# Local-attention q/k pipeline: projection, squaring and rotary hand-off, and Vector-engine step order

A Trainium2 kernel in raw Bass, reviewed for correctness before it was run.

## The reference

~~~python
import numpy as np
import jax
import jax.numpy as jnp
def _softmax(x, axis=-1):
    return jax.nn.softmax(x, axis=axis)
def _gelu(x):
    return jax.nn.gelu(x, approximate=True)
def _silu(x):
    return jax.nn.silu(x)
def _sigmoid(x):
    return jax.nn.sigmoid(x)
def _layernorm(x, axis=-1, eps=1e-05):
    m = jnp.mean(x, axis=axis, keepdims=True)
    v = jnp.var(x, axis=axis, keepdims=True)
    return (x - m) / jnp.sqrt(v + eps)
def _scatter_add(tgt, idx, src, axis=0):
    return tgt.at[idx].add(src)
def _segment_sum(src, seg, n):
    return jax.ops.segment_sum(src, seg, n)
kernel_name = 'mk_seq_preln_d1_jaxref_r8_18ed53'
def setup_inputs(seed: int=0):
    np.random.seed(seed)
    _w = jnp.asarray
    def _L0_attn_setup():
        import jax, jax.numpy as jnp
        import numpy as np
        import math
        D_MODEL = 128
        NUM_HEADS = 16
        key = jax.random.key(seed)
        k1, k2, k3 = jax.random.split(key, 3)
        B, S = (2, 256)
        x = jax.random.normal(k1, (B, S, D_MODEL), dtype=jnp.float32)
        W_kqv = jax.random.normal(k2, (D_MODEL, 3 * D_MODEL), dtype=jnp.float32) * (1.0 / math.sqrt(D_MODEL))
        m = jax.random.normal(k3, (NUM_HEADS, 1, 1), dtype=jnp.float32)
        return {'x': x, 'W_kqv': W_kqv, 'm': m}
    _L0_attn_in = _L0_attn_setup()
    def _L0_ffn_setup():
        import jax, jax.numpy as jnp
        import numpy as np
        DIM = 128
        DEPTH = 6
        HEADS = 16
        DIM_HEAD = 64
        WINDOW = 32
        INNER = HEADS * DIM_HEAD
        DIM_INNER = int(DIM * 4 * 2 / 3)
        QK_SCALE = 8.0
        def shift_tokens(t):
            a, s = jnp.split(t, 2, -1)
            s = jnp.pad(s, ((0, 0), (1, 0), (0, 0)))[:, :-1]
            return jnp.concatenate([a, s], -1)
        def l2norm(t):
            return t / jnp.maximum(jnp.linalg.norm(t, axis=-1, keepdims=True), 1e-12)
        def rotate_half(x):
            x1, x2 = jnp.split(x, 2, -1)
            return jnp.concatenate([-x2, x1], -1)
        def rotary_tables(n):
            half = jnp.arange(0, DIM_HEAD, 2, dtype=jnp.float32)
            inv_freq = 1.0 / 10000.0 ** (half / DIM_HEAD)
            t = jnp.arange(n, dtype=jnp.float32)
            freqs = t[:, None] * inv_freq[None, :]
            freqs = jnp.concatenate([freqs, freqs], -1)
            base_scale = (half + 0.4 * DIM_HEAD) / (1.4 * DIM_HEAD)
            power = (t - n // 2) / (WINDOW // 2)
            scale = base_scale[None, :] ** power[:, None]
            scale = jnp.concatenate([scale, scale], -1)
            return (freqs, scale)
        def local_attention(q, k, v):
            b, h, n, d = q.shape
            w = WINDOW
            nw = n // w
            bq = q.reshape(b, h, nw, w, d)
            bk = k.reshape(b, h, nw, w, d)
            bv = v.reshape(b, h, nw, w, d)
            def look(t):
                p = jnp.pad(t, ((0, 0), (0, 0), (1, 0), (0, 0), (0, 0)))
                return jnp.concatenate([p[:, :, :nw], p[:, :, 1:]], axis=3)
            bk2, bv2 = (look(bk), look(bv))
            seq = jnp.arange(n).reshape(nw, w)
            seq_p = jnp.pad(seq, ((1, 0), (0, 0)), constant_values=-1)
            jt = jnp.concatenate([seq_p[:nw], seq_p[1:]], axis=1)
            it = seq[:, :, None]
            jb = jt[:, None, :]
            mask = (it < jb) | (it > jb + w) | (jb == -1)
            sim = jnp.einsum('bhwie,bhwje->bhwij', bq, bk2) * QK_SCALE
            sim = jnp.where(mask, -jnp.finfo(sim.dtype).max, sim)
            attn = jax.nn.softmax(sim, -1)
            out = jnp.einsum('bhwij,bhwje->bhwie', attn, bv2)
            return out.reshape(b, h, n, d)
        def attn_layer(x, Wqkv, qs, ksc, Wo):
            b, n, _ = x.shape
            qkv = x @ Wqkv
            q, k, v = jnp.split(qkv, 3, -1)
            sh = lambda t: t.reshape(b, n, HEADS, DIM_HEAD).transpose(0, 2, 1, 3)
            q, k, v = (sh(q), sh(k), sh(v))
            q = l2norm(q) * qs
            k = l2norm(k) * ksc
            freqs, scale = rotary_tables(n)
            cos, sin = (jnp.cos(freqs), jnp.sin(freqs))
            q = q * cos * scale + rotate_half(q) * sin * scale
            inv = 1.0 / scale
            k = k * cos * inv + rotate_half(k) * sin * inv
            out = local_attention(q, k, v)
            out = out.transpose(0, 2, 1, 3).reshape(b, n, INNER)
            return out @ Wo
        def ffn_layer(x, g, bln, W1, b1, W2, b2):
            mu = x.mean(-1, keepdims=True)
            var = ((x - mu) ** 2).mean(-1, keepdims=True)
            xn = (x - mu) / jnp.sqrt(var + 1e-05) * g + bln
            hg = xn @ W1 + b1
            a, gate = jnp.split(hg, 2, -1)
            return a * jax.nn.gelu(gate, approximate=False) @ W2 + b2
        key = jax.random.key(seed)
        ks = jax.random.split(key, 8)
        B, N = (2, 256)
        init = lambda k, shape: jax.random.normal(k, shape, jnp.float32) * 0.02
        return {'x': jax.random.normal(ks[0], (B, N, DIM), jnp.float32), 'Wqkv': init(ks[1], (DEPTH, DIM, 3 * INNER)), 'q_scale': jnp.ones((DEPTH, DIM_HEAD), jnp.float32), 'k_scale': jnp.ones((DEPTH, DIM_HEAD), jnp.float32), 'Wo': init(ks[2], (DEPTH, INNER, DIM)), 'ln_g': jnp.ones((DEPTH, DIM), jnp.float32), 'ln_b': jnp.zeros((DEPTH, DIM), jnp.float32), 'W1': init(ks[3], (DEPTH, DIM, 2 * DIM_INNER)), 'b1': jnp.zeros((DEPTH, 2 * DIM_INNER), jnp.float32), 'W2': init(ks[4], (DEPTH, DIM_INNER, DIM)), 'b2': jnp.zeros((DEPTH, DIM), jnp.float32)}
    _L0_ffn_in = _L0_ffn_setup()
    _d = {'L0_attn_x': _L0_attn_in['x'], 'L0_attn_W_kqv': _L0_attn_in['W_kqv'], 'L0_attn_m': _L0_attn_in['m'], 'L0_ffn_Wqkv': _L0_ffn_in['Wqkv'], 'L0_ffn_q_scale': _L0_ffn_in['q_scale'], 'L0_ffn_k_scale': _L0_ffn_in['k_scale'], 'L0_ffn_Wo': _L0_ffn_in['Wo'], 'L0_ffn_ln_g': _L0_ffn_in['ln_g'], 'L0_ffn_ln_b': _L0_ffn_in['ln_b'], 'L0_ffn_W1': _L0_ffn_in['W1'], 'L0_ffn_b1': _L0_ffn_in['b1'], 'L0_ffn_W2': _L0_ffn_in['W2'], 'L0_ffn_b2': _L0_ffn_in['b2']}
    _x0 = _d['L0_attn_x']
    _d['L0_attn_x'] = jax.random.normal(jax.random.fold_in(jax.random.key(seed), 1), (4, 512, 128), dtype=_x0.dtype)
    del _x0
    return _d
def reference(L0_attn_x, L0_attn_W_kqv, L0_attn_m, L0_ffn_Wqkv, L0_ffn_q_scale, L0_ffn_k_scale, L0_ffn_Wo, L0_ffn_ln_g, L0_ffn_ln_b, L0_ffn_W1, L0_ffn_b1, L0_ffn_W2, L0_ffn_b2):
    def _L0_attn_ref(x, W_kqv, m):
        import jax, jax.numpy as jnp
        import numpy as np
        import math
        D_MODEL = 128
        NUM_HEADS = 16
        B, S, D = x.shape
        H = NUM_HEADS
        hd = D // H
        scale = math.sqrt(D)
        kqv = x @ W_kqv
        k, q, v = jnp.split(kqv, 3, axis=-1)
        q = q.reshape(B, S, H, hd)
        k = k.reshape(B, S, H, hd)
        v = v.reshape(B, S, H, hd)
        rel = (jnp.arange(S)[None, :] - jnp.arange(S)[:, None]).astype(x.dtype)
        bias = m[None, :, :, :] * rel[None, None, :, :]
        score = jnp.einsum('bqhd,bkhd->bhqk', q, k) / scale + bias
        causal = jnp.tril(jnp.ones((S, S), dtype=bool))
        score = jnp.where(causal[None, None, :, :], score, -jnp.inf)
        attn = jax.nn.softmax(score, axis=-1)
        out = jnp.einsum('bhqk,bkhd->bqhd', attn, v).reshape(B, S, D)
        return out
    def _L0_ffn_ref(x, Wqkv, q_scale, k_scale, Wo, ln_g, ln_b, W1, b1, W2, b2):
        import jax, jax.numpy as jnp
        import numpy as np
        DIM = 128
        DEPTH = 6
        HEADS = 16
        DIM_HEAD = 64
        WINDOW = 32
        INNER = HEADS * DIM_HEAD
        DIM_INNER = int(DIM * 4 * 2 / 3)
        QK_SCALE = 8.0
        def shift_tokens(t):
            a, s = jnp.split(t, 2, -1)
            s = jnp.pad(s, ((0, 0), (1, 0), (0, 0)))[:, :-1]
            return jnp.concatenate([a, s], -1)
        def l2norm(t):
            return t / jnp.maximum(jnp.linalg.norm(t, axis=-1, keepdims=True), 1e-12)
        def rotate_half(x):
            x1, x2 = jnp.split(x, 2, -1)
            return jnp.concatenate([-x2, x1], -1)
        def rotary_tables(n):
            half = jnp.arange(0, DIM_HEAD, 2, dtype=jnp.float32)
            inv_freq = 1.0 / 10000.0 ** (half / DIM_HEAD)
            t = jnp.arange(n, dtype=jnp.float32)
            freqs = t[:, None] * inv_freq[None, :]
            freqs = jnp.concatenate([freqs, freqs], -1)
            base_scale = (half + 0.4 * DIM_HEAD) / (1.4 * DIM_HEAD)
            power = (t - n // 2) / (WINDOW // 2)
            scale = base_scale[None, :] ** power[:, None]
            scale = jnp.concatenate([scale, scale], -1)
            return (freqs, scale)
        def local_attention(q, k, v):
            b, h, n, d = q.shape
            w = WINDOW
            nw = n // w
            bq = q.reshape(b, h, nw, w, d)
            bk = k.reshape(b, h, nw, w, d)
            bv = v.reshape(b, h, nw, w, d)
            def look(t):
                p = jnp.pad(t, ((0, 0), (0, 0), (1, 0), (0, 0), (0, 0)))
                return jnp.concatenate([p[:, :, :nw], p[:, :, 1:]], axis=3)
            bk2, bv2 = (look(bk), look(bv))
            seq = jnp.arange(n).reshape(nw, w)
            seq_p = jnp.pad(seq, ((1, 0), (0, 0)), constant_values=-1)
            jt = jnp.concatenate([seq_p[:nw], seq_p[1:]], axis=1)
            it = seq[:, :, None]
            jb = jt[:, None, :]
            mask = (it < jb) | (it > jb + w) | (jb == -1)
            sim = jnp.einsum('bhwie,bhwje->bhwij', bq, bk2) * QK_SCALE
            sim = jnp.where(mask, -jnp.finfo(sim.dtype).max, sim)
            attn = jax.nn.softmax(sim, -1)
            out = jnp.einsum('bhwij,bhwje->bhwie', attn, bv2)
            return out.reshape(b, h, n, d)
        def attn_layer(x, Wqkv, qs, ksc, Wo):
            b, n, _ = x.shape
            qkv = x @ Wqkv
            q, k, v = jnp.split(qkv, 3, -1)
            sh = lambda t: t.reshape(b, n, HEADS, DIM_HEAD).transpose(0, 2, 1, 3)
            q, k, v = (sh(q), sh(k), sh(v))
            q = l2norm(q) * qs
            k = l2norm(k) * ksc
            freqs, scale = rotary_tables(n)
            cos, sin = (jnp.cos(freqs), jnp.sin(freqs))
            q = q * cos * scale + rotate_half(q) * sin * scale
            inv = 1.0 / scale
            k = k * cos * inv + rotate_half(k) * sin * inv
            out = local_attention(q, k, v)
            out = out.transpose(0, 2, 1, 3).reshape(b, n, INNER)
            return out @ Wo
        def ffn_layer(x, g, bln, W1, b1, W2, b2):
            mu = x.mean(-1, keepdims=True)
            var = ((x - mu) ** 2).mean(-1, keepdims=True)
            xn = (x - mu) / jnp.sqrt(var + 1e-05) * g + bln
            hg = xn @ W1 + b1
            a, gate = jnp.split(hg, 2, -1)
            return a * jax.nn.gelu(gate, approximate=False) @ W2 + b2
        for i in range(DEPTH):
            x = attn_layer(shift_tokens(x), Wqkv[i], q_scale[i], k_scale[i], Wo[i]) + x
            x = ffn_layer(shift_tokens(x), ln_g[i], ln_b[i], W1[i], b1[i], W2[i], b2[i]) + x
        return x
    x = L0_attn_x
    x = x + _L0_attn_ref(_layernorm(x, axis=-1), L0_attn_W_kqv, L0_attn_m)
    x = x + _L0_ffn_ref(_layernorm(x, axis=-1), L0_ffn_Wqkv, L0_ffn_q_scale, L0_ffn_k_scale, L0_ffn_Wo, L0_ffn_ln_g, L0_ffn_ln_b, L0_ffn_W1, L0_ffn_b1, L0_ffn_W2, L0_ffn_b2)
    return x
_drawn_inputs = setup_inputs
def setup_inputs(seed=0):
    import zlib
    import numpy as np
    out = dict(_drawn_inputs(seed))
    spreads = {'L0_ffn_q_scale': (1.0, 0.6),
     'L0_ffn_k_scale': (1.0, 0.6),
     'L0_ffn_ln_g': (1.0, 0.6),
     'L0_ffn_ln_b': (0.0, 0.8),
     'L0_ffn_b1': (0.0, 0.8),
     'L0_ffn_b2': (0.0, 0.1)}
    factors = {'L0_ffn_W1': 3.916, 'L0_ffn_W2': 3.829}
    for name, (base, spread) in spreads.items():
        noise = np.random.default_rng([zlib.crc32(name.encode()), seed]).standard_normal(out[name].shape)
        drawn = base * np.exp(spread * noise) if base else spread * noise
        out[name] = jnp.asarray(drawn.astype(out[name].dtype))
    for name, factor in factors.items():
        out[name] = (out[name] * factor).astype(out[name].dtype)
    return out
~~~

## The kernel before

This version passed the check below.

Parts that the change does not touch are left out, as marked.

~~~python
from contextlib import ExitStack
import numpy as np
import concourse.bass as bass
from concourse import mybir
F32 = mybir.dt.float32
F32R = mybir.dt.float32r
BF16 = mybir.dt.bfloat16
ALU = mybir.AluOpType
ACT = mybir.ActivationFunctionType
AX_X = mybir.AxisListType.X
P = 128
SEQS, TOK, D = 4, 512, 128
CHUNKS = TOK // P
HEADS = 16
GLOBAL_DIM = D // HEADS
GROUP = 4
SLOT = P // GROUP
MAX_ROW = 3 * GLOBAL_DIM + 4
GROUPS = SEQS * GROUP
STEPS = 2 * CHUNKS
WARM_BURST = 10
WARM_STEP = 1
DEPTH = 6
DIM_HEAD = 64
INNER = HEADS * DIM_HEAD
PAIRS = INNER // P
WINDOW = 32
BLOCKS = TOK // WINDOW
QK_SCALE = 8.0
FFN = int(D * 4 * 2 / 3)
FFN_TILES = [(j * P, min(P, FFN - j * P)) for j in range(-(-FFN // P))]
NF = len(FFN_TILES)
BODIES = DEPTH * SEQS
HALVES = 2 * BODIES
LN_EPS = 1e-5
MASKED = -1e30
NORM_SHIFT = 20
NORM_CAP = 1e12
LN_EXP = "natural_log_exp_and_others"
MAX_ROWS = 64
# ... lines 41 to 58 left out
def shape_constants():
# ... lines 60 to 81 left out
    strips = [np.tile(a.reshape(GROUP, SLOT, P).transpose(1, 0, 2).reshape(SLOT, -1), (GROUP, 1))
# ... lines 83 to 107 left out
LOW_Q, LOW_K, SIGN_Q, SIGN_K, M_HI_Q, M_LO_Q, M_HI_K, M_LO_K, C_EPS, C_TINY, C_SHIFT, C_ZERO = range(12)
def build_program(nc, x, w_kqv, m, w_qkv, q_scale, k_scale, w_o, ln_g, ln_b, w_1, b_1, w_2, b_2,
                  rotary, masks, blocks, wide, out):
    with ExitStack() as ctx:
        def sb(name, shape, dt=F32):
            return ctx.enter_context(nc.sbuf_tensor(name, shape, dt))
        def sem(name):
            return ctx.enter_context(nc.semaphore(name))
        ring = [ctx.enter_context(nc.psum_tensor(f"ring{i}", [P, 2, 512], F32)) for i in range(3)]
        bank = [ring[i // 2][:, i % 2, :] for i in range(6)]
        bank += [ctx.enter_context(nc.psum_tensor(f"bank{i}", [P, 512], F32))[:, :] for i in (6, 7)]
        MASKS = 2 * P + P + TOK + 4 * P
# ... lines 120 to 125 left out
        SQUARES = 2 * P + 2 * SLOT
# ... lines 127 to 202 left out
        x_rows = nc.dram_tensor("x_rows", (P, SEQS * TOK), F32, kind="Internal").ap()
        r_rows = nc.dram_tensor("r_rows", (2, 8, TOK), F32, kind="Internal").ap()
        inv_rows = nc.dram_tensor("inv_rows", (2, 2 * 8, TOK // 2), F32, kind="Internal").ap()
# ... lines 206 to 258 left out
        s_xs = sem("xs_ready")
        s_p = sem("qk_projected")
        s_sq = sem("qk_squared")
        s_sin = sem("qk_times_sin")
        s_cos = sem("qk_times_cos")
# ... lines 264 to 308 left out
        O_BANK, TURN_BANK = bank[6], bank[7]
# ... lines 310 to 317 left out
        RING = ring_order()
        PLACE = {step: at for at, step in enumerate(RING)}
# ... lines 320 to 331 left out
        TURNS = turn_order()
        NORMS = [x for x in TURNS if x[0] in "xy"]
        def ring_pair(phase, g, i):
            return ring[PLACE[phase, g, i] % 3]
        F_BANK, N_BANK = bank[6], bank[7]
        HALF = D // 2
# ... lines 338 to 501 left out
        PARAM_LOADS = 8 + 3 + 2 * NF
        CONST_LOADS = 4 + 4
        @block.gpsimd
        def _(pool):
# ... lines 506 to 532 left out
            def shifted_parts(g, s):
                raw, hi, lo = x_shift[:, s % 2, :], xs_parts[:, 2 * (s % 2), :], xs_parts[:, 2 * (s % 2) + 1, :]
                pool.wait_ge(s_xr, 32 * (g + 1))
                if some(g - 1):
                    pool.wait_ge(s_p, PAIRS * (g - 1))
                pool.tensor_tensor(hi, raw, zero.to_broadcast([P, TOK]), ALU.add).then_inc(s_xc, 1)
                pool.wait_ge(s_xc, g + 1)
# ... lines 540 to 555 left out
            def body(l, s, par, first, last):
                g = SEQS * l + s
                for a in range(2):
                    n = 2 * g + a
                    nxt = not (last and s == SEQS - 1 and a == 1)
                    for i in range(4):
                        if nxt:
                            add(4 * n + 4 + i, 1 - a, i)
                        if s == SEQS - 1 and not last:
                            pool.wait_ge(s_p, PAIRS * g + 4 * a + i + 1)
                            split_pair(l + 1, 4 * a + i)
                        if i == 1 and not (first and s == 0 and a == 0):
# ... lines 568 to 603 left out
        def _(pe):
# ... lines 605 to 641 left out
                if grp == 0 and k == 0:
                    pe.wait_ge(a_xte, s + 1)
                if g == 0:
                    pe.wait_ge(a_m, 1)
                pe.matmul(TURN_BANK[:], (wq_pad, wk_pad)[k][:, grp * P:(grp + 1) * P], xn_t[s % 2][:],
                          start=True, stop=True).then_inc(a_proj, 1)
            def scores_by_query(g, i):
                c, pair = divmod(i, 2)
                n = (c + 1) * P
                if i == 0:
                    pe.wait_ge(a_qk, 2 * g + 2)
                ring_free(1, g, i)
                dst = ring_pair(1, g, i)
                for j in range(2):
                    rows = slice(SLOT * (2 * pair + j), SLOT * (2 * pair + j + 1))
                    pe.matmul(dst[:, j, 0:n], qa[rows, g % GROUP, c * P:(c + 1) * P], ka[g % GROUP][rows, 0:n],
                              start=True, stop=False)
                for b in reversed(range(GROUP)):
                    for j in range(2):
                        rows = slice(SLOT * (2 * pair + j), SLOT * (2 * pair + j + 1))
                        mm = pe.matmul(dst[:, j, n - P + SLOT * b:n], eye_rows[rows, b, :], causal_rows[rows, b, SLOT * b:P],
                                       start=False, stop=(b == 0))
                mm.then_inc(a_s1, 1)
            def turn_max_rows(g):
                turn_bank_free("max", g)
                pe.wait_ge(a_max, STEPS * (g + 1))
                for c in range(CHUNKS):
                    mm = pe.transpose(TURN_BANK[:, c * P:(c + 1) * P], row_max[:, g % 2, c, :], eye)
                mm.then_inc(a_tn, 1)
            def scores_by_key(g, i):
                c, pair = divmod(i, 2)
                n = TOK - c * P
                if i == 0:
                    pe.wait_ge(a_qm, g + 1)
                ring_free(2, g, i)
                dst = ring_pair(2, g, i)
                for j in range(2):
                    rows = slice(SLOT * (2 * pair + j), SLOT * (2 * pair + j + 1))
                    pe.matmul(dst[:, j, 0:n], ka[g % GROUP][rows, c * P:(c + 1) * P], qa[rows, g % GROUP, c * P:TOK],
                              start=True, stop=False)
                for b in range(GROUP):
                    for j in range(2):
                        rows = slice(SLOT * (2 * pair + j), SLOT * (2 * pair + j + 1))
                        mm = pe.matmul(dst[:, j, 0:SLOT * (b + 1)], eye_rows[rows, b, :],
                                       causal_turned_rows[rows, b, 0:SLOT * (b + 1)],
                                       start=False, stop=(b == GROUP - 1))
                mm.then_inc(a_s2, 1)
            def attend_global(g, c):
                s, grp = divmod(g, GROUP)
                pe.wait_ge(a_exp, STEPS * g + 2 * c + 2)
                if c == 0:
                    if g > 0:
                        pe.wait_ge(a_og, g)
                    pe.wait_ge(a_ve, s + 1)
                n = TOK - c * P
                for r in range(GROUP):
                    h = GROUP * grp + r
                    mm = pe.matmul(O_BANK[SLOT * r:SLOT * (r + 1), c * P:TOK], v_slots[s % 2][c][:, h * SLOT:(h + 1) * SLOT],
                                   pt_glob[:, (CHUNKS * g + c) % 3, r, 0:n], start=(c == 0), stop=(c == CHUNKS - 1),
                                   skip_group_check=True)
                mm.then_inc(a_o, 1)
            def turn_group(g):
                turn_bank_free("out", g)
                pe.wait_ge(a_og, g + 1)
                for c in range(CHUNKS):
                    mm = pe.transpose(TURN_BANK[:, c * P:(c + 1) * P], o_group[:, c * P:(c + 1) * P], eye)
                mm.then_inc(a_ot, 1)
            turn_x("x", 0)
            project_group(0, 0)
            project_group(0, 1)
            project_values(0)
            for g in range(GROUPS + 2):
                s, grp = divmod(g, GROUP)
                new, old, last = g < GROUPS, 0 < g <= GROUPS, g > 1
                if new:
                    scores_by_query(g, 0)
                if last:
                    attend_global(g - 2, 3)
                if old:
                    turn_max_rows(g - 1)
                if new:
                    scores_by_query(g, 1)
                if g + 1 < GROUPS:
                    project_group(g + 1, 0)
                if new:
                    scores_by_query(g, 2)
                if old:
                    scores_by_key(g - 1, 0)
                if last:
                    turn_group(g - 2)
                for i in range(3, STEPS):
                    if i == 5 and g + 1 < GROUPS:
                        project_group(g + 1, 1)
                    if new:
                        scores_by_query(g, i)
                    if old:
                        scores_by_key(g - 1, i - 2)
                    if old and i == 5:
                        attend_global(g - 1, 0)
                    if old and i == 7:
                        attend_global(g - 1, 1)
                    if i == 5 and ("x", s + 1) in TURNS and grp == 1:
                        turn_x("x", s + 1)
                    if i == 5 and ("v", s + 1) in TURNS and grp == 2:
                        project_values(s + 1)
                    if i == 7 and s > 0 and grp == 2:
                        turn_x("y", s - 1)
                if old:
                    scores_by_key(g - 1, 6)
                    scores_by_key(g - 1, 7)
                    attend_global(g - 1, 2)
            turn_x("y", SEQS - 1)
            def project(g, a, par, i):
                m = 8 * g + 4 * a + i
                pair = 4 * a + i
                pe.wait_ge(s_w, PAIRS * (g // SEQS) + pair + 1)
                if pair == 0:
                    pe.wait_ge(s_xs, g + 1)
                if some(m):
                    pe.wait_ge(s_cos, m)
                xs = (xs_parts[:, 2 * par, :], xs_parts[:, 2 * par + 1, :])
                for k in range(2):
                    mm = three(bank[k][:], (w_hi[:, k, pair, :], w_lo[:, k, pair, :]), xs)
                mm.then_inc(s_p, 1)
            def norm2(n, c):
                pe.wait_ge(s_sq, 4 * n + 2 * c + 2)
                if c == 0:
                    pe.wait_ge(s_ve, 4 * n + 2)
                else:
                    pe.wait_ge(s_ve, 4 * n + 4)
                for t in range(4):
                    mm = pe.matmul(N_BANK[SLOT * t:SLOT * (t + 1), :], in_head, sq[:, t // 2, t % 2, :],
                                   start=True, stop=True)
                mm.then_inc(s_n2, 1)
            def value_tile(g, a, par, t):
                n = 2 * g + a
                if t == 0:
                    pe.wait_ge(s_wv, 16 * (2 * (g // SEQS) + a + 1))
                    if isinstance(n, int) and n == 1:
                        pe.wait_ge(s_ln, 2)
                    elif some(n - 1):
                        pe.wait_ge(s_lns, n - 1)
                elif t == 1:
                    pe.wait_ge(s_ve, 4 * n + 1)
                elif t == 2:
                    if some(n):
                        pe.wait_ge(s_nm, n)
                    else:
                        pe.wait_ge(s_ln, 1)
                else:
                    pe.wait_ge(s_ve, 4 * n + 3)
                for j in range(4):
                    for pair in range(GROUP):
                        at = WINDOW * (4 * t + j)
                        mm = pe.matmul(N_BANK[SLOT * pair:SLOT * (pair + 1), j * P:(j + 1) * P],
                                       x_shift[:, par, at:at + WINDOW], wv_sb[:, 4 * a + pair, :], start=True, stop=True)
                mm.then_inc(s_v, 1)
            def max_scores(n, a, u):
                if u == 0:
                    pe.wait_ge(s_fin, 2 * n + 2)
                if some(n):
                    pe.wait_ge(s_oe, 2 * n - 1 + u)
                dst = ring[1 + u]
                for h in range(2):
                    pe.matmul(dst[:, h, :], eye16, query_mask.unsqueeze(1).to_broadcast([P, 2, 2 * P]),
                              start=True, stop=False, skip_group_check=True)
                for pair in range(2):
                    for i in range(CHUNKS):
                        for c in range(4):
                            for h in range(2):
                                rows = slice(DIM_HEAD * h, DIM_HEAD * (h + 1))
                                w = 4 * i + c
                                skip = WINDOW if w == 0 else 0
                                at = pair * 2 * P + i * 2 * WINDOW
                                q0, k0 = 2 * WINDOW * w + 1, 2 * WINDOW * (w - 1) + 1 + 2 * skip
                                mm = pe.matmul(dst[SLOT * c:SLOT * (c + 1), h, at + skip:at + 2 * WINDOW],
                                               rot16[rows, a, 2 * u + pair, 0, q0:q0 + 2 * WINDOW - 1:2],
                                               rot16[rows, a, 2 * u + pair, 1, k0:k0 + 2 * (2 * WINDOW - skip) - 1:2],
                                               start=False, stop=(pair == 1 and i == CHUNKS - 1), skip_group_check=True)
                mm.then_inc(s_s, 1)
            def turn_max(n, last):
                pe.wait_ge(s_mx, 2 * n + 2)
                if not last:
                    pe.wait_ge(s_ln, 2 * n + 3)
                else:
                    pe.wait_ge(s_lns, n)
                for i in range(CHUNKS):
                    mm = pe.matmul(N_BANK[MAX_ROWS:MAX_ROWS + 8, i * P:(i + 1) * P],
                                   neg_max[:, i:i + 29:CHUNKS], eye16, start=True, stop=True)
                mm.then_inc(s_tm, 1)
            def turned_scores(n, a, e):
                if e == 0:
                    pe.wait_ge(s_nm, n + 1)
                dst = ring[1 + e]
                for h in range(2):
                    pe.matmul(dst[:, h, :], pick[e][h], key_rows[0:MAX_ROWS + 8, :], start=True, stop=False,
                              skip_group_check=True)
                for j in range(e, BLOCKS, 2):
                    at, wide_ = WINDOW * j, queries(j, e)
                    for pair in range(GROUP):
                        for h in range(2):
                            rows = slice(DIM_HEAD * h, DIM_HEAD * (h + 1))
                            mm = pe.matmul(dst[SLOT * pair:SLOT * (pair + 1), h, at:at + wide_],
                                           rot[rows, a, pair, 1, at:at + WINDOW], rot[rows, a, pair, 0, at:at + wide_],
                                           start=False, stop=(j + 2 >= BLOCKS), skip_group_check=True)
                mm.then_inc(s_st, 1)
            def sum_probs(n, last):
                pe.wait_ge(s_e, 2 * n + 2)
                if not last:
                    pe.wait_ge(s_ln, 2 * n + 4)
                else:
                    pe.wait_ge(s_nm, n + 1)
                for e in range(2):
                    for t in range(4):
                        q = (t % 2) * TOK // 2
                        mm = pe.matmul(N_BANK[SLOT * t:SLOT * (t + 1), 0:TOK // 2], in_pair,
                                       probs[:, e, t // 2, q:q + TOK // 2], start=(e == 0), stop=(e == 1))
                mm.then_inc(s_sm, 1)
            def attend_local(n, a, e):
                if e == 0:
                    pe.wait_ge(s_ve, 4 * (n + 1))
                for j in range(e, BLOCKS, 2):
                    at, wide_ = WINDOW * j, queries(j, e)
                    for pair in range(GROUP):
                        for h in range(2):
                            keys = slice(SLOT * pair, SLOT * (pair + 1))
                            col = P * j + DIM_HEAD * h
                            mm = pe.matmul(bank[2 + pair][DIM_HEAD * h:DIM_HEAD * (h + 1), at:at + wide_],
                                           v_sb[keys, a, col:col + DIM_HEAD], probs[keys, e, h, at:at + wide_],
                                           start=(e == 0 and j == 0), stop=(e == 1 and j == BLOCKS - 1),
                                           skip_group_check=True)
                if e == 1:
                    mm.then_inc(s_o, 1)
            def ffn_parts(f):
                l = f // SEQS
                def out_proj(half):
                    def run():
                        if half == 0:
                            pe.wait_ge(s_nrm, 4 * (f + 1))
                            pe.wait_ge(s_wo, 16 * (l + 1))
                            pe.wait_ge(f_x, f + 1)
# ... lines 883 to 1003 left out
        def _(act):
# ... lines 1005 to 1079 left out
            def squares(n, i):
                m = 4 * n + i
                act.wait_ge(s_p, m + 1)
                if some(2 * n + i // 2):
                    act.wait_ge(s_n2, 2 * n + i // 2)
                act.activation(sq[:, i % 2, :, :], ring[0][:], ACT.Square).then_inc(s_sq, 1)
            def rnorm(c):
                act.wait_ge(s_n2, c + 1)
# ... lines 1088 to 1208 left out
        @block.vector
        def _(dve):
            dve.memset(wq_pad[:], 0.0).then_inc(v0, 1)
            dve.memset(wk_pad[:], 0.0).then_inc(v0, 1)
            dve.wait_ge(s_const, 16 * CONST_LOADS)
            dve.wait_ge(v0, 2)
            dve.tensor_copy(blocks_flat, blocks_raw)
            dve.tensor_copy(mask_sb[:], mask_raw).then_inc(v0, 1)
            n = GLOBAL_DIM
            for w, at in ((wq_pad, P), (wk_pad, 0)):
                for k in range(3):
                    dst = w.rearrange("p (h r) -> p h r", r=SLOT)[:, :, k * n:(k + 1) * n]
                    dve.tensor_copy(dst, wkqv_sb[:, at:at + P].rearrange("p (h r) -> p h r", r=n)).then_inc(v0, 1)
            dve.tensor_copy(m_round[:], m_col[:]).then_inc(v0, 1)
            dve.wait_ge(v0, 10)
            dve.tensor_tensor(m_lo, m_col[:], m_round[:].bitcast(F32), ALU.subtract).then_inc(v0, 1)
            dve.wait_ge(v0, 11)
            for slots in v_slots[0] + v_slots[1]:
                dve.memset(slots, 0.0)
            dve.memset(row_max[:], 0.0).then_inc(v0, 1)
            dve.wait_ge(v0, 12)
            for slots in v_slots[0] + v_slots[1]:
                dve.memset(slots.rearrange("p (h r) -> p h r", r=SLOT)[:, :, GLOBAL_DIM:GLOBAL_DIM + 1], 1.0)
            k = 12
            for i, (hi_row, lo_row) in enumerate(((M_HI_Q, M_LO_Q), (M_HI_K, M_LO_K))):
                dve.tensor_scalar(m_cols[:, 4 * i:4 * i + 4], m_lo, const(lo_row), None, ALU.mult).then_inc(v0, 1)
                k += 1
                dve.wait_ge(v0, k)
                dve.scalar_tensor_tensor(out=m_cols[:, 4 * i:4 * i + 4], in0=m_round[:].bitcast(F32),
                                         scalar=const(hi_row), in1=m_cols[:, 4 * i:4 * i + 4],
                                         op0=ALU.mult, op1=ALU.add).then_inc(v0, 1)
                k += 1
                dve.wait_ge(v0, k)
            for i, (dst, pos) in enumerate(((add_q, q_pos), (add_k, k_pos))):
                for grp in range(GROUP):
                    one = dve.tensor_scalar(dst[:, grp, :], pos, m_cols[:, 4 * i + grp:4 * i + grp + 1], None, ALU.add)
            one.then_inc(a_m, 1)
            dve.wait_ge(a_m, 1)
            dve.wait_ge(s_x, 16)
            def mean_var_of(what, s):
                n = NORMS.index((what, s))
                if what == "y":
                    dve.wait_ge(a_x1, s + 1)
                for c in range(CHUNKS):
                    one = dve.bn_stats(stats[:, c, :], x_tok[:, s * CHUNKS + c, :])
                one.then_inc(a_stat, 1)
                dve.wait_ge(a_stat, n + 1)
                for c in range(CHUNKS):
                    one = dve.bn_aggr(mean_var[:, c, :], stats[:, c, :])
                one.then_inc(a_mv, 1)
            def normalise(what, s):
                n = NORMS.index((what, s))
                if n > 0:
                    old, old_s = NORMS[n - 1]
                    dve.wait_ge(a_xt if old == "x" else a_yt, old_s + 1)
                dve.wait_ge(a_rstd, n + 1)
                for c in range(CHUNKS):
                    one = dve.tensor_scalar(x_nrm[:, c, :], x_tok[:, s * CHUNKS + c, :],
                                            mean_var[:, c, 0:1], rstd[:, c:c + 1], ALU.subtract, ALU.mult)
                one.then_inc(a_xn, 1)
            def query_max(g, i):
                c, pair = divmod(i, 2)
                dve.wait_ge(a_s1, STEPS * g + i + 1)
                at = 2 * pair * SLOT + MAX_ROW
                dve.tensor_reduce(row_max[:, g % 2, c, at:at + SLOT + 1:SLOT], ring_pair(1, g, i)[:, :, 0:(c + 1) * P],
                                  AX_X, ALU.max, negate=True).then_inc(a_max, 1)
            def max_into_rows(g):
                dve.wait_ge(a_tn, g + 1)
                dve.tensor_tensor(qa[:, g % GROUP, :], TURN_BANK[:], qa[:, g % GROUP, :].bitcast(F32), ALU.add
                                  ).then_inc(a_qm, 1)
            def heads_out(g):
                grp = g % GROUP
                heads = slice(grp * GROUP, (grp + 1) * GROUP)
                turned = TURN_BANK[:].rearrange("p (c h r) -> p c h r", c=CHUNKS, r=SLOT)
                dve.wait_ge(a_ot, g + 1)
                dve.reciprocal(g_inv[:], turned[:, :, :, GLOBAL_DIM]).then_inc(a_inv, 1)
                dve.wait_ge(a_inv, g + 1)
                dve.tensor_tensor(o_glob.rearrange("p c (h d) -> p c h d", h=HEADS)[:, :, heads, :],
                                  turned[:, :, :, 0:GLOBAL_DIM],
                                  g_inv[:].unsqueeze(3).to_broadcast([P, CHUNKS, GROUP, GLOBAL_DIM]),
                                  ALU.mult).then_inc(a_oe, 1)
            def add_residual(s):
                dve.wait_ge(a_oe, GROUP * (s + 1))
                xs_ = x_tok[:, s * CHUNKS:(s + 1) * CHUNKS, :]
                dve.tensor_tensor(xs_, xs_, o_glob, ALU.add).then_inc(a_x1, 1)
            mean_var_of("x", 0)
            normalise("x", 0)
            for g in range(GROUPS + 2):
                s, grp = divmod(g, GROUP)
                new = g < GROUPS
                if new:
                    query_max(g, 0)
                if 0 < g <= GROUPS:
                    max_into_rows(g - 1)
                if new:
                    query_max(g, 1)
                if grp == 1 and s + 1 < SEQS:
                    normalise("x", s + 1)
                if grp == 2 and s > 0:
                    normalise("y", s - 1)
                if new:
                    query_max(g, 2)
                if g > 1:
                    heads_out(g - 2)
                for i in range(3, 5 if new else 3):
                    query_max(g, i)
                for i in range(5, 8 if new else 5):
                    query_max(g, i)
                if grp == 0 and s + 1 < SEQS:
                    mean_var_of("x", s + 1)
                if grp == 1 and s > 0:
                    add_residual(s - 1)
                    mean_var_of("y", s - 1)
            normalise("y", SEQS - 1)
            def rope(g, a, i):
                n = 2 * g + a
                m = 4 * n + i
                l = g // SEQS
                if a == 0 and i == 0:
                    dve.wait_ge(s_tab, l + 1)
                dve.wait_ge(s_sq, m + 1)
                if some(m):
                    dve.wait_ge(s_swap, 32 * m)
                at = (l % 2) * 4 * TOK
                both = ring[0][:].rearrange("p a t -> p (a t)")
                dve.tensor_tensor(sin_raw[:].rearrange("p a t -> p (a t)"), both,
                                  tab_sb[:, at + 2 * TOK:at + 4 * TOK], ALU.mult).then_inc(s_sin, 1)
                if i == 0 and some(n - 1):
                    dve.wait_ge(s_st, 2 * n - 2)
                dve.tensor_tensor(rot[:, a, i, :, :].rearrange("p a t -> p (a t)"), both,
                                  tab_sb[:, at:at + 2 * TOK], ALU.mult).then_inc(s_cos, 1)
            def final(n, a, c):
                dve.wait_ge(s_rb, 32 * (2 * n + c + 1))
                dve.wait_ge(s_rot, 4 * n + 2 * c + 2)
                dst = rot[:, a, 2 * c:2 * c + 2, :, :].rearrange("p g i t -> p (g i) t")
                dve.scalar_tensor_tensor(out=dst, in0=r_all[:], scalar=NORM_CAP, in1=dst, op0=ALU.min, op1=ALU.mult
                                         ).then_inc(s_fin, 1)
            def maxima(n, u):
                if u == 0 and some(n):
                    dve.wait_ge(s_tm, n)
                dve.wait_ge(s_s, 2 * n + u + 1)
                dve.tensor_reduce(neg_max[:, 16 * u:16 * (u + 1)],
                                  ring[1 + u][:].rearrange("p h (g k) -> p (h g) k", k=2 * WINDOW),
                                  AX_X, ALU.max, negate=True).then_inc(s_mx, 1)
            def ffn_parts(f):
                l = f // SEQS
                at = (f % SEQS) * TOK
                def mid():
                    dve.wait_ge(f_wo, f + 1)
                    dve.tensor_tensor(x_mid[:], F_BANK[:], state[:, bass.ds(at, TOK)], ALU.add).then_inc(f_mid, 1)
                    dve.memset(x_sh[HALF:P, 0:1], 0.0)
                    dve.wait_ge(f_mid, f + 1)
                    dve.tensor_copy(x_sh[0:HALF, :], x_mid[0:HALF, :])
                    dve.tensor_copy(x_sh[HALF:P, 1:TOK], x_mid[HALF:P, 0:TOK - 1]).then_inc(f_sh, 1)
                def centre():
                    dve.wait_ge(f_mean, f + 1)
                    dve.tensor_tensor(x_cen, x_sh, F_BANK[:], ALU.subtract).then_inc(f_cen, 1)
                def norm():
                    dve.wait_ge(f_rstd, f + 1)
                    shift = vecs[:, 1, bass.ds(l, 1)]
                    dve.scalar_tensor_tensor(out=y_f, in0=x_cen, scalar=vecs[:, 0, bass.ds(l, 1)],
                                             in1=rstd_f, op0=ALU.mult, op1=ALU.mult).then_inc(f_y, 1)
                    dve.wait_ge(f_y, f + 1)
                    dve.tensor_scalar(y_hi, y_f, shift, None, ALU.add).then_inc(f_yhi, 1)
                    dve.wait_ge(f_yhi, f + 1)
                    dve.scalar_tensor_tensor(out=y_lo, in0=y_f, scalar=shift, in1=y_hi.bitcast(F32),
                                             op0=ALU.add, op1=ALU.subtract).then_inc(f_ylo, 1)
                def product(j):
                    def run():
                        n = FFN_TILES[j][1]
                        if j == 0:
                            dve.wait_ge(f_gelu, f + 1)
                        dve.wait_ge(f_h, 2 * NF * f + NF + j + 1)
                        dve.scalar_tensor_tensor(out=gates[0:n, j, :], in0=F_BANK[0:n, :],
                                                 scalar=b1_sb[0:n, NF + j, bass.ds(l, 1)], in1=gates[0:n, j, :],
                                                 op0=ALU.add, op1=ALU.mult).then_inc(f_he, 1)
                    return run
                def residual():
                    dve.wait_ge(f_w2, f + 1)
                    dve.scalar_tensor_tensor(out=state[:, bass.ds(at, TOK)], in0=F_BANK[:],
                                             scalar=vecs[:, 2, bass.ds(l, 1)], in1=x_mid[:],
                                             op0=ALU.add, op1=ALU.add).then_inc(f_x, 1)
                return {"mid": mid, "centre": centre, "norm": norm, "p0": product(0), "p1": product(1),
                        "p2": product(2), "residual": residual}
            def nothing():
                pass
            def body(g, new=True, old=True, last=False):
                mine = ffn_parts(g - 1) if new else {}
                late = ffn_parts(g - 2) if old else {}
                for a in range(2):
                    n = 2 * g + a
                    end = last and a == 1
                    gn, an = (g, 1) if a == 0 else (g + 1, 0)
                    if not end:
                        rope(gn, an, 0)
                    final(n, a, 1)
                    if a == 0:
                        late.get("p0", nothing)()
                    else:
                        mine.get("centre", nothing)()
                    if not end:
                        rope(gn, an, 1)
                    maxima(n, 0)
                    if a == 0:
                        late.get("p1", nothing)()
                    maxima(n, 1)
                    if a == 0:
                        late.get("p2", nothing)()
                    if not end:
                        rope(gn, an, 2)
                    if a == 0:
                        late.get("residual", nothing)()
                    else:
                        mine.get("norm", nothing)()
                    if not end:
                        rope(gn, an, 3)
                        final(n + 1, 1 - a, 0)
                    if a == 0:
                        mine.get("mid", nothing)()
            dve.wait_ge(s_par, 16 * PARAM_LOADS)
            dve.wait_ge(a_state, SEQS)
            dve.wait_ge(s_xst, 16)
            dve.memset(x_shift[HALF:P, :, 0:1], 0.0).then_inc(f_x, 1)
            for i in range(4):
                rope(0, 0, i)
            final(0, 0, 0)
            body(0, new=False, old=False)
            body(1, old=False)
            for g in range(2, BODIES - 1):
                body(g)
            body(BODIES - 1, last=True)
            late, mine = ffn_parts(BODIES - 2), ffn_parts(BODIES - 1)
            for key in ("p0", "p1", "p2", "residual"):
                late[key]()
            for key in ("mid", "centre", "norm", "p0", "p1", "p2", "residual"):
                mine[key]()
            for i in range(SEQS * CHUNKS):
                dve.wait_ge(o_t, i // 4 + 1)
                if i == 0:
                    dve.wait_ge(s_xre, 16)
                dve.tensor_tensor(x_out[:, i, :], x_out[:, i, :], bank[(i // 4) % 2][:, (i % 4) * P:(i % 4 + 1) * P],
                                  ALU.add).then_inc(o_e, 1)
_INS = ['L0_attn_x', 'L0_attn_W_kqv', 'L0_attn_m', 'L0_ffn_Wqkv', 'L0_ffn_q_scale', 'L0_ffn_k_scale', 'L0_ffn_Wo',
        'L0_ffn_ln_g', 'L0_ffn_ln_b', 'L0_ffn_W1', 'L0_ffn_b1', 'L0_ffn_W2', 'L0_ffn_b2']
def kernel(**inputs):
    import concourse.bacc as bacc
    from concourse.bass_utils import run_bass_kernel_spmd
    nc = bacc.Bacc("TRN2", target_bir_lowering=False, num_devices=1)
    arrays, args = {}, []
    masks, blocks, wide = shape_constants()
    host = [(name, np.ascontiguousarray(inputs[name])) for name in _INS]
    host += [("rotary", rotary_constants()), ("masks", masks), ("blocks", blocks), ("wide", wide)]
    for name, a in host:
        arrays[f"in_{name}"] = a
        args.append(nc.dram_tensor(f"in_{name}", a.shape, mybir.dt.from_np(a.dtype), kind="ExternalInput").ap())
    out = nc.dram_tensor("out_0", (SEQS, TOK, D), F32, kind="ExternalOutput").ap()
    build_program(nc, *args, out)
    r = run_bass_kernel_spmd(nc, [arrays], core_ids=[0])
    return r.results[0]["out_0"]
~~~

## The change

The rotary multiply on the Vector engine is to start as soon as a q/k projection lands in PSUM, instead of after the Scalar engine has squared it. Both consumers then work on the projection together, and the next projection waits for both before it overwrites the banks. The second normalisation step of a half is also moved ahead of the next half's first rotary step, so that the score matmuls can begin sooner.

~~~diff
--- before.py
+++ after.py
@@ -758,8 +758,9 @@
                 if pair == 0:
                     pe.wait_ge(s_xs, g + 1)
                 if some(m):
                     pe.wait_ge(s_cos, m)
+                    pe.wait_ge(s_sq, m)
                 xs = (xs_parts[:, 2 * par, :], xs_parts[:, 2 * par + 1, :])
                 for k in range(2):
                     mm = three(bank[k][:], (w_hi[:, k, pair, :], w_lo[:, k, pair, :]), xs)
                 mm.then_inc(s_p, 1)
@@ -1325,9 +1326,9 @@
                 m = 4 * n + i
                 l = g // SEQS
                 if a == 0 and i == 0:
                     dve.wait_ge(s_tab, l + 1)
-                dve.wait_ge(s_sq, m + 1)
+                dve.wait_ge(s_p, m + 1)
                 if some(m):
                     dve.wait_ge(s_swap, 32 * m)
                 at = (l % 2) * 4 * TOK
                 both = ring[0][:].rearrange("p a t -> p (a t)")
@@ -1398,11 +1399,11 @@
                 for a in range(2):
                     n = 2 * g + a
                     end = last and a == 1
                     gn, an = (g, 1) if a == 0 else (g + 1, 0)
+                    final(n, a, 1)
                     if not end:
                         rope(gn, an, 0)
-                    final(n, a, 1)
                     if a == 0:
                         late.get("p0", nothing)()
                     else:
                         mine.get("centre", nothing)()
~~~

## The check

The check is the build for the chip, then a run in the instruction-level simulator with its race detector on. The run must end, and the outputs must be finite and agree with the reference within bounds. The ways it can end:

A. it passes
B. a data race: two accesses to the same memory (SBUF, PSUM or DRAM) that nothing orders, a PSUM bank conflict among them
C. a semaphore race: a wait that different increments can meet, or an increment or clear that is not ordered with a wait and can change what the wait sees
D. deadlock or hang: instructions wait on each other for ever, whether the build finds the cycle, the simulator stops, or the run times out
E. NaN or inf turns up in an output or on the way
F. wrong values: finite, but they differ from the reference by more than the check allows
G. a read of memory that was never written or still holds another tile's data, or an access out of bounds
H. the build refuses the kernel: no space, an operand or instruction that the hardware rules do not allow, or a check of the builder such as low-precision accumulation
I. the chip stops the program with an error

## The review, before the run

**`ring[0]` (banks 0 and 1): most risk.** PE fills both banks in `project` and increments `s_p`. There are two readers:
- ACT: `act.activation(sq[:, i % 2, :, :], ring[0][:], ACT.Square)`, behind `s_p >= m + 1` and `s_n2`.
- DVE: two `tensor_tensor` calls in `rope` that read `both`, a view of all of `ring[0]`.

Before, `dve.wait_ge(s_sq, m + 1)` put the DVE reads after the ACT read. Now `dve.wait_ge(s_p, m + 1)` releases DVE on the same event that releases ACT.

With m = 0, PE raises `s_p` to 1. ACT may then square banks 0 and 1 on all 128 partitions while DVE multiplies the same banks by the sine table. No semaphore runs from ACT to DVE or back for that m, and this holds for all 192 projections.

No value changes, since both only read. But the Trainium skill's "PSUM — Partial Sum Buffer" page says that two engines on one bank and quadrant at once collide, reads against reads included. It names the ACT-read with DVE-read pair and asks for a semaphore guard by bank. In the code shown, other PSUM fills appear to have one reading engine; this was the one fill with two, and the removed wait was what kept them apart. Whether the detector counts a read pair as a bank conflict is the remaining doubt.

**Overwriting `ring[0]`.** `project(m)` now waits for `s_cos >= m` and `s_sq >= m`. Rope m-1 makes `s_cos` equal m and squares m-1 makes `s_sq` equal m, so both readers finish before the write. The old code got the second fact through DVE. At the end, the transposes into banks 0 and 1 follow the last `norm2`, whose `s_sq >= 4n+4` covers the last ACT read. Safe.

**Semaphore counts.** `s_p`, `s_sq` and `s_cos` each rise by one per m from a single engine. There are 48 halves of 4 steps, so each ends at 192. No wait can be met by a different increment. Safe.

**`sq`.** ACT still waits on `s_n2` before reusing a slot, and `norm2` waits on `s_sq` directly. Neither relied on rope. Safe.

**`sin_raw` and `rot`.** Rope still waits `s_swap >= 32 * m` before rewriting `sin_raw`. At i = 0 it still waits `s_st >= 2 * n - 2`, which covers `turned_scores(n-2)` on the same half of `rot`. `final(n, a, 1)` writes half `a` and `rope(gn, an, 0)` writes half `1 - a`, so swapping them creates no overlap. Safe.

**`r_all`.** `final(n, a, 1)` waits for `s_rb` at 32 * (2n + 2), so the reload has landed. `final(n, a, 0)` stays earlier in DVE order. Safe.

**Order swap and deadlock.** `final(n, a, 1)` now precedes rope m = 4n+4. Its chain must therefore not need `s_sin` or `s_cos` at 4n+5.
- `s_rot >= 4n+4` comes from pool `add(4n+3)`, issued one half earlier. That is fine.
- `s_rb` comes from `norm2(n, 1)`, `rnorm(2n+1)` and DMAs. Old squares 4n+4 waited `s_n2 >= 2n+2`, and rope 4n+4 waited on those squares. So PE must already run `norm2(n, 1)` before `project` of m = 4n+5, or the old version would have hung.
- The rest is hidden. If the DMA queue issues the swap for m = 4n+4 ahead of the broadcast for (n, 1), it waits on a rope that now waits on that broadcast. ACT running squares 4n+5 before `rnorm(2n+1)` would close a similar cycle. Either order is possible but would be odd for a latency-critical chain.

**The new PE wait.** Old `s_cos >= m` already implied `s_sq >= m`, so `pe.wait_ge(s_sq, m)` adds no cycle.

**Shapes, numerics, uninitialised reads.** No operand, dtype or formula changes. Rope reads only after `s_p`, which follows the last matmul of the pair.

Least trust: the two unordered readers of `ring[0]`, then the final/rope swap against the hidden DMA order.

Chances: A 27%, B 53%, C 1%, D 15%, E 1%, F 1%, G 1%, H 0.5%, I 0.5%.

Forecast: B

## The result

The version failed with a data race.

~~~text
PsumBankConflict: PSUM bank conflict (core 0): Activation READ(ring0) and the earlier DVE READ(ring0) both use PSUM bank 0, partitions 0-31, and nothing orders them: the earlier instruction is DVE instruction #320 and engine Activation is only synchronized with DVE instructions through #318. Two engines may not access one 2048-byte PSUM bank within the same 32-partition quadrant at the same time, reads included and whether or not their bytes overlap (here partitions 0-127 on DVE and 0-127 on Activation): the bank is one single-ported RAM per partition and the hardware does not arbitrate. On trn2 the NEFF runs to completion and NRT reports TRAINIUM_NC_ERROR_TYPE_PSUM_COLLISION (NRT_EXEC_COMPLETED_WITH_ERR, code 1004), a colliding read can return corrupted data and a colliding Activation or DVE write is mostly dropped; measured for every pairing of a PE write, an Activation read or write and a DVE read or write in one block, clean across quadrants and across banks. Order the two with a semaphore wait, or put them on different banks. (neuron-cc's scheduler fences such pairs, in a pass concourse does not run; Tile serializes the accesses to each PSUM bank.)
Prior Instruction I-37536 : DVE TensorTensor out=[dt.float32@rot_set:[[8192, 128], [1, 1024]]] in=[dt.float32@ring0_set:[[1024, 128], [1, 1024]], dt.float32@tab_sb_set:[[4096, 128], [1, 1024]]] op=AluOpType.mult  update:S[qk_times_cos]++1
Current Instruction I-34338 : ACT Activation wait:S[qk_projected]>=1 out=[dt.float32@sq_set:[[2048, 128], [1, 1024]]] in=[dt.float32@ring0_set:[[1024, 128], [1, 1024]], 0, 1, 0] func=ActivationFunctionType.Square  update:S[qk_squared]++1
~~~

## The repair

A later version passed the same check. Against the failing version:

~~~diff
--- before.py
+++ after.py
@@ -753,19 +753,18 @@
             turn_x("y", SEQS - 1)
             def project(g, a, par, i):
                 m = 8 * g + 4 * a + i
                 pair = 4 * a + i
                 pe.wait_ge(s_w, PAIRS * (g // SEQS) + pair + 1)
                 if pair == 0:
                     pe.wait_ge(s_xs, g + 1)
                 if some(m):
                     pe.wait_ge(s_cos, m)
-                    pe.wait_ge(s_sq, m)
                 xs = (xs_parts[:, 2 * par, :], xs_parts[:, 2 * par + 1, :])
                 for k in range(2):
                     mm = three(bank[k][:], (w_hi[:, k, pair, :], w_lo[:, k, pair, :]), xs)
                 mm.then_inc(s_p, 1)
             def norm2(n, c):
                 pe.wait_ge(s_sq, 4 * n + 2 * c + 2)
                 if c == 0:
                     pe.wait_ge(s_ve, 4 * n + 2)
                 else:
@@ -1321,19 +1320,19 @@
                     add_residual(s - 1)
                     mean_var_of("y", s - 1)
             normalise("y", SEQS - 1)
             def rope(g, a, i):
                 n = 2 * g + a
                 m = 4 * n + i
                 l = g // SEQS
                 if a == 0 and i == 0:
                     dve.wait_ge(s_tab, l + 1)
-                dve.wait_ge(s_p, m + 1)
+                dve.wait_ge(s_sq, m + 1)
                 if some(m):
                     dve.wait_ge(s_swap, 32 * m)
                 at = (l % 2) * 4 * TOK
                 both = ring[0][:].rearrange("p a t -> p (a t)")
                 dve.tensor_tensor(sin_raw[:].rearrange("p a t -> p (a t)"), both,
                                   tab_sb[:, at + 2 * TOK:at + 4 * TOK], ALU.mult).then_inc(s_sin, 1)
                 if i == 0 and some(n - 1):
                     dve.wait_ge(s_st, 2 * n - 2)
                 dve.tensor_tensor(rot[:, a, i, :, :].rearrange("p a t -> p (a t)"), both,
~~~

## Which parts matter

Each of these was run through the same check:

- only the part of the repair at lines 762 to 762 (from `pe.wait_ge(s_sq, m)`) of the failing version: failed with a data race, as before
- only the part of the repair at lines 1330 to 1330 (from `dve.wait_ge(s_p, m + 1)`) of the failing version: passed the check

## Why

The fault is in `rope`, where `dve.wait_ge(s_sq, m + 1)` became `dve.wait_ge(s_p, m + 1)`. Each fill of `ring[0]` (banks 0 and 1) by `project` has two readers. ACT reads it in `act.activation(sq[:, i % 2, :, :], ring[0][:], ACT.Square)`, and DVE reads it through `both` in two multiplies. The old wait put both DVE reads after the square. The new wait releases DVE on the same PE increment that releases ACT, so these waits no longer order one reader against the other.

The message comes from the first projection. The ACT instruction waits for `S[qk_projected]>=1`. `squares` waits for `m + 1` on `s_p`, so this is m = 0.
- PE runs `project` for m = 0, and `mm.then_inc(s_p, 1)` raises `s_p` to 1.
- ACT may now square. At m = 0 the guarded `s_n2` wait has the argument 0, and the printed instruction shows only the `s_p` wait.
- DVE's wait for m = 0 is also `s_p >= 1`. It runs the sine multiply and then the cosine multiply into `rot`, which carries `update:S[qk_times_cos]++1`.
- The detector meets the ACT read with the cosine multiply, DVE #320, already recorded. ACT is synchronized with DVE only through #318. Both instructions cover partitions 0-127, and the conflict is reported for bank 0, partitions 0-31.

The bytes are only read, so this is not a read-write hazard. The conflict is over the bank itself, which two engines may not use at once in one quadrant. At every later m the two waits have the same form, and ACT and DVE both work between `project(m)` and `project(m+1)`. The same pair then lacks this order too, unless another wait, such as one on an ACT step whose place in ACT's order is left out, supplies one. The run stopped at the first report, so the later trips were not seen.

The change added `pe.wait_ge(s_sq, m)`, which together with the `s_cos` wait orders both readers before the next write. It does nothing between the two readers of one fill.

Of the repair, only line 1330 matters: restoring `dve.wait_ge(s_sq, m + 1)` alone passed. `s_sq` reaches m + 1 only when square m is done, so DVE enters the banks after ACT has left them. ACT's next read, square m + 1, waits for project m + 1, which waits for `s_cos >= m + 1`, so it follows the DVE reads of rope m. This is a real order, so it cures the fault and does not merely hide it.

Line 762, which removes `pe.wait_ge(s_sq, m)`, has nothing to do with the cure. Alone it failed with a data race. With line 1330 restored the wait is harmless and redundant, because rope m - 1 then waits for `s_sq >= m` before it raises `s_cos` to m. The version with only line 1330 kept the wait, and the full repair dropped it; both passed.

Moving `final(n, a, 1)` ahead of `rope(gn, an, 0)` is also unrelated. The repair does not touch it, so it is present in both passing versions.

The runs do not settle how far the two reads overlap in time, or whether a pass was possible by giving the two readers separate banks.

## On a chip

Yes, if the two reads overlap in time, which the shared semaphore allows but no chip run here shows. The Trainium skill's "PSUM — Partial Sum Buffer" page reports that a ScalarE read against a VectorE read of one bank and quadrant raised a collision error on every execute of overlapping streams, with the run finishing under status 1004 and colliding reads mostly returning wrong data. The tool message also gives status 1004 and says that a colliding read can return corrupted data, so more than a checker rule is at stake.

## The review in hindsight

The forecast was right, and it named the cause. The deciding step was "No semaphore runs from ACT to DVE or back for that m", worked at m = 0, together with the rule that two reads from different engines also collide. The report has that pair of engines at that trip, with DVE's cosine multiply where the review named the sine multiply.

One sentence was too mild: "No value changes, since both only read." It holds for program semantics, but the rule cited right after it goes with corrupted reads on the chip, so the review should have said that values can change there.

The 15% on deadlock went to the `final`/`rope` swap, whose DMA and ACT order lies in lines left out. The passing versions keep that swap, so the concern is closed. The finding that the old `s_cos >= m` already implied `s_sq >= m` also held: the repair drops the PE wait and passes.

## What to carry to other kernels

When a wait on another consumer's semaphore is replaced by a wait on the producer's, list every engine that reads the same PSUM bank. The old wait may have looked like needless serialization while being the only thing that kept two readers off one bank and quadrant. Reads by two engines need an order there just as a read and a write do. Making the next writer wait for both readers protects the data from being overwritten, but it puts no order between the readers themselves.
